# A change to a kernel

A Trainium2 kernel in Tile for eight cores. Each change is traced through the code before it is run; then its result is given, and at the end why.

## The inputs

From the reference program:

~~~python
kernel_name = 'mk_decoder_preln_d1_seqx_r8_2e1750'
~~~

The reference program's inputs, by name, type and shape, before any split over the cores:

~~~text
x: bfloat16 [16, 128, 256]
ctx_512: bfloat16 [16, 128, 64]
L0_attn_Wq: bfloat16 [256, 256]
L0_attn_Wk: bfloat16 [256, 64]
L0_attn_Wv: bfloat16 [256, 64]
L0_attn_Wo: bfloat16 [256, 256]
L0_attn_bo: bfloat16 [256]
L0_xattn_q_norm_w: bfloat16 [256]
L0_xattn_k_norm_w: bfloat16 [64]
L0_xattn_w_out: bfloat16 [256, 256]
L0_ffn_router_w: bfloat16 [256, 8]
L0_ffn_w1: bfloat16 [8, 256, 1024]
L0_ffn_w2: bfloat16 [8, 512, 256]
L0_ffn_w_gate: bfloat16 [256, 1024]
L0_ffn_w_up: bfloat16 [256, 1024]
L0_ffn_w_down: bfloat16 [1024, 256]
~~~

## The kernel

This version passes the check below.

~~~python
import numpy as np
import ml_dtypes
import concourse.bass as bass
import concourse.tile as tile
from concourse import mybir
F32 = mybir.dt.float32
BF16 = mybir.dt.bfloat16
F16 = mybir.dt.float16
U32 = mybir.dt.uint32
ACTF = mybir.ActivationFunctionType
ALU = mybir.AluOpType
EPS = 1e-5
GRP = [list(range(8))]
def input_shard_spec():
    ax = ("core_a", "core_b", "hbm")
    return {"x": (ax, None, None), "ctx_512": (ax, None, None)}
def _rope_tables():
    inv = (1.0 / np.float32(10000.0) ** (np.arange(0, 16, 2, dtype=np.float32) / np.float32(16))).astype(np.float32)
    fr = np.outer(np.arange(128, dtype=np.float32), inv).astype(np.float32)
    emb = np.concatenate([fr, fr], -1)
    return np.cos(emb).astype(np.float32), np.sin(emb).astype(np.float32)
def kernel(tc: tile.TileContext, ins: dict, outs: list) -> None:
    nc = tc.nc
    bf = ml_dtypes.bfloat16
    cos, sin = _rope_tables()
    k_i = np.arange(128)[:, None]
    q_i = np.arange(128)[None, :]
    mask = np.where(k_i <= q_i, 0.0, -1e30).astype(np.float32)
    c_bf = np.concatenate([np.eye(128, dtype=np.float32), np.tile(mask, (1, 4))], 1).astype(bf)
    c_f = np.concatenate([cos, sin, np.tile(np.arange(8, dtype=np.float32)[None], (128, 1))], 1).astype(np.float32)
    cbf_d = nc.inline_tensor(c_bf, name="cbf")
    c16_d = nc.inline_tensor(np.eye(128, dtype=np.float16), name="c16")
    cf_d = nc.inline_tensor(c_f, name="cf")
    out = outs[0]
    with (
        tc.sbuf_pool(name="w", bufs=1) as wp,
        tc.sbuf_pool(name="s", bufs=4) as sp,
        tc.sbuf_pool(name="a", bufs=2) as ap,
        tc.psum_pool(name="pr", bufs=1) as ppr,
        tc.psum_pool(name="pb", bufs=6) as pb,
    ):
        x_sb = [wp.tile([128, 256], BF16, name=f"x_sb{b}") for b in range(2)]
        nc.sync.dma_start(out=x_sb[0][:], in_=ins["x"][0, :, :])
        ident16 = wp.tile([128, 128], F16, name="ident16")
        nc.scalar.dma_start(out=ident16[:], in_=c16_d[:, :])
        nc.sync.dma_start(out=x_sb[1][:], in_=ins["x"][1, :, :])
        wq0 = wp.tile([128, 2, 256], BF16, name="wq0")
        wk0 = wp.tile([128, 2, 64], BF16, name="wk0")
        wv = wp.tile([128, 2, 64], BF16, name="wv")
        nc.scalar.dma_start(out=wq0[:], in_=ins["L0_attn_Wq"].rearrange("(c p) n -> p c n", p=128))
        nc.sync.dma_start(out=wk0[:], in_=ins["L0_attn_Wk"].rearrange("(c p) n -> p c n", p=128))
        cbf = wp.tile([128, 640], BF16, name="cbf_sb")
        nc.scalar.dma_start(out=cbf[:], in_=cbf_d[:, :])
        nc.sync.dma_start(out=wv[:], in_=ins["L0_attn_Wv"].rearrange("(c p) n -> p c n", p=128))
        bo = wp.tile([1, 256], BF16, name="bo")
        nc.scalar.dma_start(out=bo[:], in_=ins["L0_attn_bo"][:].unsqueeze(0))
        ctx = wp.tile([128, 2, 64], BF16, name="ctx")
        nc.gpsimd.dma_start(out=ctx[:], in_=ins["ctx_512"].rearrange("b t c -> t b c"))
        cf = wp.tile([128, 40], F32, name="cf_sb")
        nc.gpsimd.dma_start(out=cf[:], in_=cf_d[:, :])
        qw = wp.tile([128, 256], BF16, name="qw")
        kw = wp.tile([128, 64], BF16, name="kw")
        nc.gpsimd.dma_start(out=kw[:], in_=ins["L0_xattn_k_norm_w"][:].partition_broadcast(128))
        nc.gpsimd.dma_start(out=qw[:], in_=ins["L0_xattn_q_norm_w"][:].partition_broadcast(128))
        wo = wp.tile([128, 2, 256], BF16, name="wo")
        nc.sync.dma_start(out=wo[:], in_=ins["L0_attn_Wo"].rearrange("(c p) n -> p c n", p=128))
        wx = wp.tile([128, 2, 256], BF16, name="wx")
        nc.sync.dma_start(out=wx[:], in_=ins["L0_xattn_w_out"].rearrange("(c p) n -> p c n", p=128))
        rw = wp.tile([128, 2, 8], BF16, name="rw")
        nc.sync.dma_start(out=rw[:], in_=ins["L0_ffn_router_w"].rearrange("(c p) n -> p c n", p=128))
        wg = wp.tile([128, 2, 1024], BF16, name="wg")
        wu = wp.tile([128, 2, 1024], BF16, name="wu")
        wd = wp.tile([128, 8, 256], BF16, name="wd")
        nc.sync.dma_start(out=wg[:], in_=ins["L0_ffn_w_gate"].rearrange("(c p) n -> p c n", p=128))
        nc.sync.dma_start(out=wu[:], in_=ins["L0_ffn_w_up"].rearrange("(c p) n -> p c n", p=128))
        nc.sync.dma_start(out=wd[:], in_=ins["L0_ffn_w_down"].rearrange("(c p) n -> p c n", p=128))
        w1 = []
        w2 = []
        for e in range(8):
            t1 = wp.tile([128, 2, 1024], BF16, name=f"w1_{e}")
            t2 = wp.tile([128, 4, 256], BF16, name=f"w2_{e}")
            nc.sync.dma_start(out=t1[:], in_=ins["L0_ffn_w1"][e, :, :].rearrange("(c p) n -> p c n", p=128))
            nc.sync.dma_start(out=t2[:], in_=ins["L0_ffn_w2"][e, :, :].rearrange("(c p) n -> p c n", p=128))
            w1.append(t1)
            w2.append(t2)
        ident = cbf[:, 0:128]
        maskb = cbf[:, 128:640]
        cos_t = cf[:, 0:16]
        sin_t = cf[:, 16:32]
        iota8 = cf[:, 32:40]
        mhalf = wp.tile([128, 1], F32, name="mhalf")
        nc.gpsimd.memset(mhalf[:], -0.5)
        ones1 = wp.tile([1, 128], BF16, name="ones1")
        nc.gpsimd.memset(ones1[:], 1.0)
        wq = wp.tile([128, 2, 4, 4, 32], BF16, name="wq")
        wk = wp.tile([128, 2, 4, 32], BF16, name="wk")
        nc.vector.memset(wq[:], 0.0)
        nc.vector.memset(wk[:], 0.0)
        va = []
        vx = []
        for b in range(2):
            t = wp.tile([128, 4, 17], F16, name=f"va{b}")
            nc.gpsimd.memset(t[:, :, 16:17], 1.0)
            va.append(t)
            t = wp.tile([128, 4, 17], BF16, name=f"vx{b}")
            nc.gpsimd.memset(t[:, :, 16:17], 1.0)
            vx.append(t)
        nc.vector.tensor_copy(
            wk[:, :, :, 0:16].rearrange("p c g d -> p (c g) d"), wk0[:].rearrange("p c (g d) -> p (c g) d", g=4)
        )
        for kc in range(2):
            nc.scalar.copy(wq[:, kc, :, :, 0:16], wq0[:, kc, :].rearrange("p (g s d) -> p s g d", g=4, s=4))
        res = [ppr.tile([128, 256], F32, name=f"res{b}") for b in range(2)]
        cs = wp.tile([128, 4, 4, 2, 16], F16, name="cs")
        wxT = wp.tile([128, 2, 256], BF16, name="wxT")
        kxT = [wp.tile([128, 128], F16, name=f"kxT{b}") for b in range(2)]
        def layernorm(src, dst, c_eps):
            st = sp.tile([128, 6], F32, name="st")
            mv = sp.tile([128, 2], F32, name="mv")
            rs = sp.tile([128, 1], F32, name="rs")
            nc.vector.bn_stats(st[:], src)
            nc.vector.bn_aggr(mv[:], st[:])
            nc.gpsimd.tensor_scalar(rs[:], mv[:, 1:2], c_eps, None, op0=ALU.add)
            nc.gpsimd.tensor_tensor(rs[:], rs[:], mhalf[:], op=ALU.pow)
            nc.vector.tensor_scalar(dst, src, mv[:, 0:1], rs[:], op0=ALU.subtract, op1=ALU.mult)
        def setup_k():
            ksq = wp.tile([128, 2, 64], F32, name="ksq")
            kss = wp.tile([128, 2], F32, name="kss")
            krs = wp.tile([128, 2], F32, name="krs")
            for b in range(2):
                nc.vector.scalar_tensor_tensor(
                    ksq[:, b, :],
                    ctx[:, b, :],
                    1.0 / 64,
                    ctx[:, b, :],
                    op0=ALU.mult,
                    op1=ALU.mult,
                    accum_out=kss[:, b : b + 1],
                )
            nc.gpsimd.tensor_scalar(kss[:], kss[:], EPS, None, op0=ALU.add)
            nc.gpsimd.tensor_tensor(krs[:], kss[:], mhalf[:].to_broadcast([128, 2]), op=ALU.pow)
            for b in range(2):
                t = wp.tile([128, 64], F32, name=f"kkw{b}")
                nc.gpsimd.tensor_scalar(t[:], ctx[:, b, :], krs[:, b : b + 1], None, op0=ALU.mult)
                nc.gpsimd.tensor_tensor(t[:], t[:], kw[:], op=ALU.mult)
                c = wp.tile([128, 4, 16], F32, name=f"kc{b}")
                s = wp.tile([128, 4, 16], F32, name=f"ks{b}")
                tv = t[:].rearrange("p (g d) -> p g d", g=4)
                nc.gpsimd.tensor_tensor(c[:], tv, cos_t.unsqueeze(1).to_broadcast([128, 4, 16]), op=ALU.mult)
                nc.gpsimd.tensor_tensor(s[:], tv, sin_t.unsqueeze(1).to_broadcast([128, 4, 16]), op=ALU.mult)
                kx = wp.tile([128, 4, 32], F16, name=f"kx{b}")
                nc.gpsimd.tensor_tensor(kx[:, :, 0:8], c[:, :, 0:8], s[:, :, 8:16], op=ALU.subtract)
                nc.gpsimd.tensor_tensor(kx[:, :, 8:16], c[:, :, 8:16], s[:, :, 0:8], op=ALU.add)
                nc.gpsimd.tensor_copy(kx[:, :, 16:24], kx[:, :, 8:16])
                nc.gpsimd.tensor_tensor(kx[:, :, 24:32], s[:, :, 8:16], c[:, :, 0:8], op=ALU.subtract)
                nc.gpsimd.tensor_copy(vx[b][:, :, 0:16], ctx[:, b, :].rearrange("p (g d) -> p g d", g=4))
                tp = pb.tile([128, 128], F16, name="tp", tag="b")
                nc.tensor.transpose(tp[:], kx[:].rearrange("p g d -> p (g d)"), ident16[:])
                nc.vector.tensor_copy(kxT[b][:], tp[:])
            qw_v = qw[:].rearrange("p (g s d) -> p s g d", g=4, s=4)
            for j, tab in enumerate((cos_t, sin_t)):
                nc.gpsimd.tensor_tensor(
                    cs[:, :, :, j, :], qw_v, tab.unsqueeze(1).unsqueeze(1).to_broadcast([128, 4, 4, 16]), op=ALU.mult
                )
            tp = pb.tile([128, 2, 256], BF16, name="tp", tag="b")
            for kc in range(2):
                for oc in range(2):
                    nc.tensor.transpose(
                        tp[:, kc, oc * 128 : (oc + 1) * 128], wx[:, oc, kc * 128 : (kc + 1) * 128], ident
                    )
            nc.scalar.copy(wxT[:], tp[:])
        def attend(qT, kT, kp, v, scale, wmat, b):
            P = ap.tile([128, 4, 512], F16, name="P")
            scs = []
            for g in range(4):
                sc = pb.tile([128, 512], F32, name="sc", tag="b")
                nc.tensor.matmul(sc[:], ident, maskb, start=True, stop=False)
                scs.append(sc)
                if g % 2 == 1:
                    for j in (g - 1, g):
                        nc.tensor.matmul(
                            scs[j][:],
                            kT[32 * j : 32 * j + kp, :],
                            qT[32 * j : 32 * j + kp, :, :].rearrange("p s q -> p (s q)"),
                            start=False,
                            stop=True,
                            tile_position=(32 * j, 0),
                        )
                        nc.scalar.activation(P[:, j, :], scs[j][:], ACTF.Exp, scale=scale)
                    yield
            o = pb.tile([128, 16, 17], F32, name="o", tag="b")
            rd = ap.tile([128, 16], F32, name="rd")
            cx = ap.tile([128, 16, 16], F16, name="cx")
            for h in range(16):
                g, s = h // 4, h % 4
                nc.tensor.matmul(o[:, h, :], P[:, g, s * 128 : (s + 1) * 128], v[:, g, :], start=True, stop=True)
            nc.vector.reciprocal(rd[:], o[:, :, 16])
            nc.vector.tensor_tensor(cx[:], o[:, :, 0:16], rd[:].unsqueeze(2).to_broadcast([128, 16, 16]), op=ALU.mult)
            tp = pb.tile([128, 2, 128], F16, name="tp", tag="b")
            for kc in range(2):
                nc.tensor.transpose(
                    tp[:, kc, :], cx[:, kc * 8 : kc * 8 + 8, :].rearrange("p h d -> p (h d)"), ident16[:]
                )
            cxT = ap.tile([128, 2, 128], F16, name="cxT")
            nc.vector.tensor_copy(cxT[:], tp[:])
            for kc in range(2):
                nc.tensor.matmul(res[b][:], cxT[:, kc, :], wmat[:, kc, :], start=False, stop=False, skip_group_check=True)
            yield
        xT3 = [wp.tile([128, 2, 128], F16, name=f"xT3_{b}") for b in range(2)]
        G = [wp.tile([128, 8], F32, name=f"G{b}") for b in range(2)]
        def attention(b):
            xn = ap.tile([128, 256], F16, name="xn")
            layernorm(x_sb[b][:], xn[:], EPS)
            tp = pb.tile([128, 2, 128], F16, name="tp", tag="b")
            for kc in range(2):
                nc.tensor.transpose(tp[:, kc, :], xn[:, kc * 128 : (kc + 1) * 128], ident16[:])
            xnT = ap.tile([128, 2, 128], F16, name="xnT")
            nc.vector.tensor_copy(xnT[:], tp[:])
            yield
            kv = pb.tile([128, 192], F32, name="kv", tag="b")
            for kc in range(2):
                nc.tensor.matmul(
                    kv[:, 0:128],
                    wk[:, kc, :, :].rearrange("p g d -> p (g d)"),
                    xnT[:, kc, :],
                    start=(kc == 0),
                    stop=(kc == 1),
                )
            kT = ap.tile([128, 128], F16, name="kT")
            nc.vector.tensor_copy(kT[:], kv[:, 0:128])
            qp = pb.tile([128, 4, 128], F32, name="qp", tag="b")
            for s in range(4):
                for kc in range(2):
                    nc.tensor.matmul(
                        qp[:, s, :],
                        wq[:, kc, s, :, :].rearrange("p g d -> p (g d)"),
                        xnT[:, kc, :],
                        start=(kc == 0),
                        stop=(kc == 1),
                    )
            qT = ap.tile([128, 4, 128], F16, name="qT")
            nc.scalar.copy(qT[:], qp[:])
            vp = pb.tile([128, 64], F32, name="vp", tag="b")
            for kc in range(2):
                nc.tensor.matmul(vp[:], xnT[:, kc, :], wv[:, kc, :], start=(kc == 0), stop=(kc == 1))
            nc.vector.tensor_copy(va[b][:, :, 0:16], vp[:].rearrange("p (g d) -> p g d", g=4))
            nc.tensor.matmul(res[b][:], ident, x_sb[b][:], start=True, stop=False, skip_group_check=True)
            nc.tensor.matmul(res[b][:], ones1[:], bo[:], start=False, stop=False, skip_group_check=True)
            yield
            yield from attend(qT, kT, 16, va[b], 0.25, wo, b)
            c2 = EPS * EPS / (1 + EPS)
            xn = ap.tile([128, 256], F16, name="xn")
            layernorm(res[b][:], xn[:], c2)
            ab = ap.tile([128, 4, 4, 2, 16], F16, name="ab")
            xv = xn[:].rearrange("p (g s d) -> p s g d", g=4, s=4)
            for j in range(2):
                nc.vector.tensor_tensor(ab[:, :, :, j, :], xv, cs[:, :, :, j, :], op=ALU.mult)
            yield
            tp = pb.tile([128, 4, 128], F16, name="tp", tag="b")
            for s in range(4):
                nc.tensor.transpose(tp[:, s, :], ab[:, s, :, :, :].rearrange("p g j d -> p (g j d)"), ident16[:])
            qT = ap.tile([128, 4, 128], F16, name="qT")
            nc.vector.tensor_copy(qT[:], tp[:])
            yield
            yield from attend(qT, kxT[b], 32, vx[b], 0.25 * (1 + EPS) ** -0.5, wxT, b)
            xn = ap.tile([128, 256], F16, name="xn")
            layernorm(res[b][:], xn[:], EPS)
            tp = pb.tile([128, 2, 128], F16, name="tp", tag="b")
            for kc in range(2):
                nc.tensor.transpose(tp[:, kc, :], xn[:, kc * 128 : (kc + 1) * 128], ident16[:])
            nc.vector.tensor_copy(xT3[b][:], tp[:])
            yield
        def route(b):
            lp = pb.tile([128, 8], F32, name="lp", tag="b")
            for kc in range(2):
                nc.tensor.matmul(lp[:], xT3[b][:, kc, :], rw[:, kc, :], start=(kc == 0), stop=(kc == 1))
            lg = sp.tile([128, 8], F32, name="lg")
            nc.vector.tensor_copy(lg[:], lp[:])
            m8 = sp.tile([128, 8], F32, name="m8")
            i8 = sp.tile([128, 8], U32, name="i8")
            nc.vector.max(m8[:], lg[:])
            nc.vector.max_index(i8[:], m8[:], lg[:])
            i8f = sp.tile([128, 2], F32, name="i8f")
            nc.gpsimd.tensor_copy(i8f[:], i8[:, 0:2])
            d = sp.tile([128, 1], F32, name="d")
            nc.gpsimd.tensor_sub(d[:], m8[:, 0:1], m8[:, 1:2])
            th = sp.tile([128, 1], F32, name="th")
            nc.scalar.activation(th[:], d[:], ACTF.Tanh, scale=0.5)
            s12 = sp.tile([128, 2], F32, name="s12")
            nc.gpsimd.tensor_scalar(s12[:, 0:1], th[:], 0.5, 0.5, op0=ALU.mult, op1=ALU.add)
            nc.gpsimd.tensor_scalar(s12[:, 1:2], th[:], -0.5, 0.5, op0=ALU.mult, op1=ALU.add)
            g1 = sp.tile([128, 8], F32, name="g1")
            g2 = sp.tile([128, 8], F32, name="g2")
            nc.gpsimd.tensor_scalar(g1[:], iota8, i8f[:, 0:1], s12[:, 0:1], op0=ALU.is_equal, op1=ALU.mult)
            nc.gpsimd.tensor_scalar(g2[:], iota8, i8f[:, 1:2], s12[:, 1:2], op0=ALU.is_equal, op1=ALU.mult)
            nc.gpsimd.tensor_add(G[b][:], g1[:], g2[:])
        def glu(fg, fu, b):
            gp = pb.tile([128, 4, 128], F32, name="gp", tag="b")
            up = pb.tile([128, 4, 128], F32, name="up", tag="b")
            for pt, fn in ((gp, fg), (up, fu)):
                for c in range(4):
                    for kc in range(2):
                        nc.tensor.matmul(pt[:, c, :], fn(c, kc), xT3[b][:, kc, :], start=(kc == 0), stop=(kc == 1))
            sg = ap.tile([128, 4, 128], BF16, name="sg")
            nc.scalar.activation(sg[:], gp[:], ACTF.Silu)
            hT = ap.tile([128, 4, 128], BF16, name="hT")
            nc.vector.tensor_tensor(hT[:], sg[:], up[:], op=ALU.mult)
            return hT
        mine = [wp.tile([128, 256], BF16, name=f"mine{b}") for b in range(2)]
        acc = [wp.tile([128, 256], F32, name=f"acc{b}") for b in range(2)]
        def moe(b):
            for half in range(2):
                o = half * 512
                hT = glu(
                    lambda c, kc: wg[:, kc, o + c * 128 : o + (c + 1) * 128],
                    lambda c, kc: wu[:, kc, o + c * 128 : o + (c + 1) * 128],
                    b,
                )
                for c in range(4):
                    nc.tensor.matmul(
                        res[b][:],
                        hT[:, c, :],
                        wd[:, half * 4 + c, :],
                        start=False,
                        stop=(half == 1 and c == 3),
                        skip_group_check=True,
                    )
                if half == 0:
                    route(b)
            nc.scalar.copy(acc[b][:], res[b][:])
            for e in range(8):
                hT = glu(
                    lambda c, kc: w1[e][:, kc, c * 128 : (c + 1) * 128],
                    lambda c, kc: w1[e][:, kc, 512 + c * 128 : 512 + (c + 1) * 128],
                    b,
                )
                y = pb.tile([128, 256], F32, name="y", tag="b")
                for c in range(4):
                    nc.tensor.matmul(y[:], hT[:, c, :], w2[e][:, c, :], start=(c == 0), stop=(c == 3))
                dst = mine[b] if e == 7 else acc[b]
                nc.vector.scalar_tensor_tensor(
                    dst[:], y[:], G[b][:, e : e + 1], acc[b][:], op0=ALU.mult, op1=ALU.add
                )
        a0 = attention(0)
        a1 = attention(1)
        next(a0)
        next(a1)
        setup_k()
        done = False
        while True:
            r0 = next(a0, "end")
            r1 = next(a1, "end")
            if r0 == "end" and r1 == "end":
                break
        every = [wp.tile([128, 8, 256], BF16, name=f"every{b}") for b in range(2)]
        out_v = out.rearrange("(r b) t c -> b t r c", b=2)
        for b in range(2):
            moe(b)
            with tc.collective(replica_groups=GRP, shared_outs=[every[b][:]], sems=1) as cc:
                (recv,) = cc.sems
                inc = cc.remote_dma_broadcast_einops(
                    every[b][:], mine[b][:], remote_sem=recv, repeat="R p f -> S p R f"
                )
                cc.wait_inc(recv, inc, acquire=[every[b][:]])
            nc.sync.dma_start(out=out_v[b], in_=every[b][:])
~~~

## The check

Each version is built for the chip and then run in the instruction-level simulator with its race detector on. The run must end, and the outputs must be finite and agree with the reference within bounds. A version can fail by a data race, a semaphore race, a deadlock, NaN or inf, wrong values, a read of memory that it has not written, or a refusal by the build. The simulator fills memory that was never written with NaN and refuses most reads of bytes that still belong to an earlier tile. Tile gives a tile its slot at its first write; tiles of one tag take their slots in the order in which the code first writes them, while other ready work may be reordered; a deadlock over slots is found when the kernel is built.

## Change 1, to the kernel above

~~~diff
--- before.py
+++ after.py
@@ -40,81 +40,72 @@
         tc.psum_pool(name="pb", bufs=6) as pb,
     ):
         x_sb = [wp.tile([128, 256], BF16, name=f"x_sb{b}") for b in range(2)]
-        nc.sync.dma_start(out=x_sb[0][:], in_=ins["x"][0, :, :])
         ident16 = wp.tile([128, 128], F16, name="ident16")
-        nc.scalar.dma_start(out=ident16[:], in_=c16_d[:, :])
-        nc.sync.dma_start(out=x_sb[1][:], in_=ins["x"][1, :, :])
         wq0 = wp.tile([128, 2, 256], BF16, name="wq0")
         wk0 = wp.tile([128, 2, 64], BF16, name="wk0")
         wv = wp.tile([128, 2, 64], BF16, name="wv")
-        nc.scalar.dma_start(out=wq0[:], in_=ins["L0_attn_Wq"].rearrange("(c p) n -> p c n", p=128))
-        nc.sync.dma_start(out=wk0[:], in_=ins["L0_attn_Wk"].rearrange("(c p) n -> p c n", p=128))
         cbf = wp.tile([128, 640], BF16, name="cbf_sb")
-        nc.scalar.dma_start(out=cbf[:], in_=cbf_d[:, :])
-        nc.sync.dma_start(out=wv[:], in_=ins["L0_attn_Wv"].rearrange("(c p) n -> p c n", p=128))
         bo = wp.tile([1, 256], BF16, name="bo")
-        nc.scalar.dma_start(out=bo[:], in_=ins["L0_attn_bo"][:].unsqueeze(0))
         ctx = wp.tile([128, 2, 64], BF16, name="ctx")
-        nc.gpsimd.dma_start(out=ctx[:], in_=ins["ctx_512"].rearrange("b t c -> t b c"))
         cf = wp.tile([128, 40], F32, name="cf_sb")
-        nc.gpsimd.dma_start(out=cf[:], in_=cf_d[:, :])
         qw = wp.tile([128, 256], BF16, name="qw")
         kw = wp.tile([128, 64], BF16, name="kw")
-        nc.gpsimd.dma_start(out=kw[:], in_=ins["L0_xattn_k_norm_w"][:].partition_broadcast(128))
-        nc.gpsimd.dma_start(out=qw[:], in_=ins["L0_xattn_q_norm_w"][:].partition_broadcast(128))
         wo = wp.tile([128, 2, 256], BF16, name="wo")
-        nc.sync.dma_start(out=wo[:], in_=ins["L0_attn_Wo"].rearrange("(c p) n -> p c n", p=128))
         wx = wp.tile([128, 2, 256], BF16, name="wx")
-        nc.sync.dma_start(out=wx[:], in_=ins["L0_xattn_w_out"].rearrange("(c p) n -> p c n", p=128))
         rw = wp.tile([128, 2, 8], BF16, name="rw")
-        nc.sync.dma_start(out=rw[:], in_=ins["L0_ffn_router_w"].rearrange("(c p) n -> p c n", p=128))
         wg = wp.tile([128, 2, 1024], BF16, name="wg")
         wu = wp.tile([128, 2, 1024], BF16, name="wu")
         wd = wp.tile([128, 8, 256], BF16, name="wd")
-        nc.sync.dma_start(out=wg[:], in_=ins["L0_ffn_w_gate"].rearrange("(c p) n -> p c n", p=128))
-        nc.sync.dma_start(out=wu[:], in_=ins["L0_ffn_w_up"].rearrange("(c p) n -> p c n", p=128))
-        nc.sync.dma_start(out=wd[:], in_=ins["L0_ffn_w_down"].rearrange("(c p) n -> p c n", p=128))
-        w1 = []
-        w2 = []
+        w1 = [wp.tile([128, 2, 1024], BF16, name=f"w1_{e}") for e in range(8)]
+        w2 = [wp.tile([128, 4, 256], BF16, name=f"w2_{e}") for e in range(8)]
+        wq = wp.tile([128, 2, 4, 4, 32], BF16, name="wq")
+        wk = wp.tile([128, 2, 4, 32], BF16, name="wk")
+        mhalf = wp.tile([128, 1], F32, name="mhalf")
+        ones1 = wp.tile([1, 128], BF16, name="ones1")
+        va = [wp.tile([128, 4, 17], F16, name=f"va{b}") for b in range(2)]
+        vx = [wp.tile([128, 4, 17], BF16, name=f"vx{b}") for b in range(2)]
+        def rows(ap):
+            return ap.rearrange("(c p) n -> p c n", p=128)
+        nc.sync.dma_start(out=x_sb[0][:], in_=ins["x"][0, :, :])
+        nc.scalar.dma_start(out=cbf[:], in_=cbf_d[:, :])
+        nc.sync.dma_start(out=x_sb[1][:], in_=ins["x"][1, :, :])
+        nc.scalar.dma_start(out=ident16[:], in_=c16_d[:, :])
+        nc.sync.dma_start(out=wk0[:], in_=rows(ins["L0_attn_Wk"]))
+        nc.scalar.dma_start(out=wq0[:], in_=rows(ins["L0_attn_Wq"]))
+        nc.sync.dma_start(out=wv[:], in_=rows(ins["L0_attn_Wv"]))
+        nc.gpsimd.dma_start(out=ctx[:], in_=ins["ctx_512"].rearrange("b t c -> t b c"))
+        nc.gpsimd.dma_start(out=kw[:], in_=ins["L0_xattn_k_norm_w"][:].partition_broadcast(128))
+        nc.sync.dma_start(out=cf[:], in_=cf_d[:, :])
+        nc.sync.dma_start(out=qw[:], in_=ins["L0_xattn_q_norm_w"][:].partition_broadcast(128))
+        nc.sync.dma_start(out=bo[:], in_=ins["L0_attn_bo"][:].unsqueeze(0))
+        nc.sync.dma_start(out=wo[:], in_=rows(ins["L0_attn_Wo"]))
+        nc.sync.dma_start(out=wx[:], in_=rows(ins["L0_xattn_w_out"]))
+        nc.sync.dma_start(out=rw[:], in_=rows(ins["L0_ffn_router_w"]))
+        nc.sync.dma_start(out=wg[:], in_=rows(ins["L0_ffn_w_gate"]))
+        nc.sync.dma_start(out=wu[:], in_=rows(ins["L0_ffn_w_up"]))
+        nc.sync.dma_start(out=wd[:], in_=rows(ins["L0_ffn_w_down"]))
         for e in range(8):
-            t1 = wp.tile([128, 2, 1024], BF16, name=f"w1_{e}")
-            t2 = wp.tile([128, 4, 256], BF16, name=f"w2_{e}")
-            nc.sync.dma_start(out=t1[:], in_=ins["L0_ffn_w1"][e, :, :].rearrange("(c p) n -> p c n", p=128))
-            nc.sync.dma_start(out=t2[:], in_=ins["L0_ffn_w2"][e, :, :].rearrange("(c p) n -> p c n", p=128))
-            w1.append(t1)
-            w2.append(t2)
+            nc.sync.dma_start(out=w1[e][:], in_=rows(ins["L0_ffn_w1"][e, :, :]))
+            nc.sync.dma_start(out=w2[e][:], in_=rows(ins["L0_ffn_w2"][e, :, :]))
         ident = cbf[:, 0:128]
         maskb = cbf[:, 128:640]
         cos_t = cf[:, 0:16]
         sin_t = cf[:, 16:32]
         iota8 = cf[:, 32:40]
-        mhalf = wp.tile([128, 1], F32, name="mhalf")
+        nc.vector.memset(wk[:], 0.0)
+        nc.vector.memset(wq[:], 0.0)
         nc.gpsimd.memset(mhalf[:], -0.5)
-        ones1 = wp.tile([1, 128], BF16, name="ones1")
         nc.gpsimd.memset(ones1[:], 1.0)
-        wq = wp.tile([128, 2, 4, 4, 32], BF16, name="wq")
-        wk = wp.tile([128, 2, 4, 32], BF16, name="wk")
-        nc.vector.memset(wq[:], 0.0)
-        nc.vector.memset(wk[:], 0.0)
-        va = []
-        vx = []
         for b in range(2):
-            t = wp.tile([128, 4, 17], F16, name=f"va{b}")
-            nc.gpsimd.memset(t[:, :, 16:17], 1.0)
-            va.append(t)
-            t = wp.tile([128, 4, 17], BF16, name=f"vx{b}")
-            nc.gpsimd.memset(t[:, :, 16:17], 1.0)
-            vx.append(t)
-        nc.vector.tensor_copy(
-            wk[:, :, :, 0:16].rearrange("p c g d -> p (c g) d"), wk0[:].rearrange("p c (g d) -> p (c g) d", g=4)
-        )
-        for kc in range(2):
-            nc.scalar.copy(wq[:, kc, :, :, 0:16], wq0[:, kc, :].rearrange("p (g s d) -> p s g d", g=4, s=4))
+            nc.gpsimd.memset(va[b][:, :, 16:17], 1.0)
+            nc.gpsimd.memset(vx[b][:, :, 16:17], 1.0)
         res = [ppr.tile([128, 256], F32, name=f"res{b}") for b in range(2)]
         cs = wp.tile([128, 4, 4, 2, 16], F16, name="cs")
         wxT = wp.tile([128, 2, 256], BF16, name="wxT")
         kxT = [wp.tile([128, 128], F16, name=f"kxT{b}") for b in range(2)]
-        def layernorm(src, dst, c_eps):
+        ksc = wp.tile([128, 2], F32, name="ksc")
+        kx = wp.tile([128, 2, 4, 32], F16, name="kx")
+        def stats(src, c_eps):
             st = sp.tile([128, 6], F32, name="st")
             mv = sp.tile([128, 2], F32, name="mv")
             rs = sp.tile([128, 1], F32, name="rs")
@@ -122,11 +113,20 @@
             nc.vector.bn_aggr(mv[:], st[:])
             nc.gpsimd.tensor_scalar(rs[:], mv[:, 1:2], c_eps, None, op0=ALU.add)
             nc.gpsimd.tensor_tensor(rs[:], rs[:], mhalf[:], op=ALU.pow)
-            nc.vector.tensor_scalar(dst, src, mv[:, 0:1], rs[:], op0=ALU.subtract, op1=ALU.mult)
-        def setup_k():
+            return mv, rs
+        def normed(src, mv, rs):
+            xn = ap.tile([128, 256], F16, name="xn")
+            nc.vector.tensor_scalar(xn[:], src, mv[:, 0:1], rs[:], op0=ALU.subtract, op1=ALU.mult)
+            return xn
+        def pad_weights():
+            nc.vector.tensor_copy(
+                wk[:, :, :, 0:16].rearrange("p c g d -> p (c g) d"), wk0[:].rearrange("p c (g d) -> p (c g) d", g=4)
+            )
+            for kc in range(2):
+                nc.scalar.copy(wq[:, kc, :, :, 0:16], wq0[:, kc, :].rearrange("p (g s d) -> p s g d", g=4, s=4))
+        def setup_k_pool():
             ksq = wp.tile([128, 2, 64], F32, name="ksq")
             kss = wp.tile([128, 2], F32, name="kss")
-            krs = wp.tile([128, 2], F32, name="krs")
             for b in range(2):
                 nc.vector.scalar_tensor_tensor(
                     ksq[:, b, :],
@@ -137,57 +137,69 @@
                     op1=ALU.mult,
                     accum_out=kss[:, b : b + 1],
                 )
+            t = wp.tile([128, 2, 64], F32, name="kkw")
+            c = wp.tile([128, 8, 16], F32, name="kc")
+            s = wp.tile([128, 8, 16], F32, name="ks")
+            nc.gpsimd.tensor_tensor(t[:], ctx[:], kw[:].unsqueeze(1).to_broadcast([128, 2, 64]), op=ALU.mult)
+            tv = t[:].rearrange("p b (g d) -> p (b g) d", g=4)
+            nc.gpsimd.tensor_tensor(c[:], tv, cos_t.unsqueeze(1).to_broadcast([128, 8, 16]), op=ALU.mult)
+            nc.gpsimd.tensor_tensor(s[:], tv, sin_t.unsqueeze(1).to_broadcast([128, 8, 16]), op=ALU.mult)
+            kv = kx[:].rearrange("p b g d -> p (b g) d")
+            nc.gpsimd.tensor_tensor(kv[:, :, 0:8], c[:, :, 0:8], s[:, :, 8:16], op=ALU.subtract)
+            nc.gpsimd.tensor_tensor(kv[:, :, 8:16], c[:, :, 8:16], s[:, :, 0:8], op=ALU.add)
+            nc.gpsimd.tensor_tensor(kv[:, :, 16:24], c[:, :, 8:16], s[:, :, 0:8], op=ALU.add)
+            nc.gpsimd.tensor_tensor(kv[:, :, 24:32], s[:, :, 8:16], c[:, :, 0:8], op=ALU.subtract)
             nc.gpsimd.tensor_scalar(kss[:], kss[:], EPS, None, op0=ALU.add)
-            nc.gpsimd.tensor_tensor(krs[:], kss[:], mhalf[:].to_broadcast([128, 2]), op=ALU.pow)
+            nc.gpsimd.tensor_tensor(ksc[:], kss[:], mhalf[:].to_broadcast([128, 2]), op=ALU.pow)
+            nc.gpsimd.tensor_scalar(ksc[:], ksc[:], 0.25 * (1 + EPS) ** -0.5, None, op0=ALU.mult)
             for b in range(2):
-                t = wp.tile([128, 64], F32, name=f"kkw{b}")
-                nc.gpsimd.tensor_scalar(t[:], ctx[:, b, :], krs[:, b : b + 1], None, op0=ALU.mult)
-                nc.gpsimd.tensor_tensor(t[:], t[:], kw[:], op=ALU.mult)
-                c = wp.tile([128, 4, 16], F32, name=f"kc{b}")
-                s = wp.tile([128, 4, 16], F32, name=f"ks{b}")
-                tv = t[:].rearrange("p (g d) -> p g d", g=4)
-                nc.gpsimd.tensor_tensor(c[:], tv, cos_t.unsqueeze(1).to_broadcast([128, 4, 16]), op=ALU.mult)
-                nc.gpsimd.tensor_tensor(s[:], tv, sin_t.unsqueeze(1).to_broadcast([128, 4, 16]), op=ALU.mult)
-                kx = wp.tile([128, 4, 32], F16, name=f"kx{b}")
-                nc.gpsimd.tensor_tensor(kx[:, :, 0:8], c[:, :, 0:8], s[:, :, 8:16], op=ALU.subtract)
-                nc.gpsimd.tensor_tensor(kx[:, :, 8:16], c[:, :, 8:16], s[:, :, 0:8], op=ALU.add)
-                nc.gpsimd.tensor_copy(kx[:, :, 16:24], kx[:, :, 8:16])
-                nc.gpsimd.tensor_tensor(kx[:, :, 24:32], s[:, :, 8:16], c[:, :, 0:8], op=ALU.subtract)
                 nc.gpsimd.tensor_copy(vx[b][:, :, 0:16], ctx[:, b, :].rearrange("p (g d) -> p g d", g=4))
-                tp = pb.tile([128, 128], F16, name="tp", tag="b")
-                nc.tensor.transpose(tp[:], kx[:].rearrange("p g d -> p (g d)"), ident16[:])
-                nc.vector.tensor_copy(kxT[b][:], tp[:])
+        def setup_cs():
             qw_v = qw[:].rearrange("p (g s d) -> p s g d", g=4, s=4)
             for j, tab in enumerate((cos_t, sin_t)):
-                nc.gpsimd.tensor_tensor(
+                nc.vector.tensor_tensor(
                     cs[:, :, :, j, :], qw_v, tab.unsqueeze(1).unsqueeze(1).to_broadcast([128, 4, 4, 16]), op=ALU.mult
                 )
+        def setup_pe():
+            for b in range(2):
+                tp = pb.tile([128, 128], F16, name="tp", tag="b")
+                nc.tensor.transpose(tp[:], kx[:, b, :, :].rearrange("p g d -> p (g d)"), ident16[:])
+                nc.vector.tensor_copy(kxT[b][:], tp[:])
             tp = pb.tile([128, 2, 256], BF16, name="tp", tag="b")
             for kc in range(2):
                 for oc in range(2):
                     nc.tensor.transpose(
                         tp[:, kc, oc * 128 : (oc + 1) * 128], wx[:, oc, kc * 128 : (kc + 1) * 128], ident
                     )
-            nc.scalar.copy(wxT[:], tp[:])
-        def attend(qT, kT, kp, v, scale, wmat, b):
-            P = ap.tile([128, 4, 512], F16, name="P")
+            nc.vector.tensor_copy(wxT[:], tp[:])
+        def masks():
             scs = []
             for g in range(4):
                 sc = pb.tile([128, 512], F32, name="sc", tag="b")
                 nc.tensor.matmul(sc[:], ident, maskb, start=True, stop=False)
                 scs.append(sc)
-                if g % 2 == 1:
-                    for j in (g - 1, g):
-                        nc.tensor.matmul(
-                            scs[j][:],
-                            kT[32 * j : 32 * j + kp, :],
-                            qT[32 * j : 32 * j + kp, :, :].rearrange("p s q -> p (s q)"),
-                            start=False,
-                            stop=True,
-                            tile_position=(32 * j, 0),
-                        )
-                        nc.scalar.activation(P[:, j, :], scs[j][:], ACTF.Exp, scale=scale)
-                    yield
+            return scs
+        def transp(xn):
+            tp = pb.tile([128, 2, 128], F16, name="tp", tag="b")
+            for kc in range(2):
+                nc.tensor.transpose(tp[:, kc, :], xn[:, kc * 128 : (kc + 1) * 128], ident16[:])
+            return tp
+        def attend(scs, qT, kT, kp, v, scale, wmat, b):
+            P = ap.tile([128, 4, 512], F16, name="P")
+            if scs is None:
+                scs = masks()
+            for j in range(4):
+                nc.tensor.matmul(
+                    scs[j][:],
+                    kT[32 * j : 32 * j + kp, :],
+                    qT[32 * j : 32 * j + kp, :, :].rearrange("p s q -> p (s q)"),
+                    start=False,
+                    stop=True,
+                    tile_position=(32 * j, 0),
+                )
+            for j in range(4):
+                nc.scalar.activation(P[:, j, :], scs[j][:], ACTF.Exp, scale=scale)
+            yield
             o = pb.tile([128, 16, 17], F32, name="o", tag="b")
             rd = ap.tile([128, 16], F32, name="rd")
             cx = ap.tile([128, 16, 16], F16, name="cx")
@@ -196,27 +208,25 @@
                 nc.tensor.matmul(o[:, h, :], P[:, g, s * 128 : (s + 1) * 128], v[:, g, :], start=True, stop=True)
             nc.vector.reciprocal(rd[:], o[:, :, 16])
             nc.vector.tensor_tensor(cx[:], o[:, :, 0:16], rd[:].unsqueeze(2).to_broadcast([128, 16, 16]), op=ALU.mult)
-            tp = pb.tile([128, 2, 128], F16, name="tp", tag="b")
-            for kc in range(2):
-                nc.tensor.transpose(
-                    tp[:, kc, :], cx[:, kc * 8 : kc * 8 + 8, :].rearrange("p h d -> p (h d)"), ident16[:]
-                )
+            yield
+            tp = transp(cx[:].rearrange("p h d -> p (h d)"))
             cxT = ap.tile([128, 2, 128], F16, name="cxT")
             nc.vector.tensor_copy(cxT[:], tp[:])
             for kc in range(2):
                 nc.tensor.matmul(res[b][:], cxT[:, kc, :], wmat[:, kc, :], start=False, stop=False, skip_group_check=True)
-            yield
         xT3 = [wp.tile([128, 2, 128], F16, name=f"xT3_{b}") for b in range(2)]
         G = [wp.tile([128, 8], F32, name=f"G{b}") for b in range(2)]
         def attention(b):
-            xn = ap.tile([128, 256], F16, name="xn")
-            layernorm(x_sb[b][:], xn[:], EPS)
-            tp = pb.tile([128, 2, 128], F16, name="tp", tag="b")
-            for kc in range(2):
-                nc.tensor.transpose(tp[:, kc, :], xn[:, kc * 128 : (kc + 1) * 128], ident16[:])
+            scs = masks() if b == 0 else None
+            mv, rs = stats(x_sb[b][:], EPS)
+            yield
+            xn = normed(x_sb[b][:], mv, rs)
+            tp = transp(xn)
+            yield
             xnT = ap.tile([128, 2, 128], F16, name="xnT")
             nc.vector.tensor_copy(xnT[:], tp[:])
-            yield
+            if b == 0:
+                pad_weights()
             kv = pb.tile([128, 192], F32, name="kv", tag="b")
             for kc in range(2):
                 nc.tensor.matmul(
@@ -226,8 +236,6 @@
                     start=(kc == 0),
                     stop=(kc == 1),
                 )
-            kT = ap.tile([128, 128], F16, name="kT")
-            nc.vector.tensor_copy(kT[:], kv[:, 0:128])
             qp = pb.tile([128, 4, 128], F32, name="qp", tag="b")
             for s in range(4):
                 for kc in range(2):
@@ -238,19 +246,21 @@
                         start=(kc == 0),
                         stop=(kc == 1),
                     )
+            for kc in range(2):
+                nc.tensor.matmul(kv[:, 128:192], xnT[:, kc, :], wv[:, kc, :], start=(kc == 0), stop=(kc == 1))
+            kT = ap.tile([128, 128], F16, name="kT")
+            nc.vector.tensor_copy(kT[:], kv[:, 0:128])
             qT = ap.tile([128, 4, 128], F16, name="qT")
             nc.scalar.copy(qT[:], qp[:])
-            vp = pb.tile([128, 64], F32, name="vp", tag="b")
-            for kc in range(2):
-                nc.tensor.matmul(vp[:], xnT[:, kc, :], wv[:, kc, :], start=(kc == 0), stop=(kc == 1))
-            nc.vector.tensor_copy(va[b][:, :, 0:16], vp[:].rearrange("p (g d) -> p g d", g=4))
+            nc.vector.tensor_copy(va[b][:, :, 0:16], kv[:, 128:192].rearrange("p (g d) -> p g d", g=4))
+            yield
             nc.tensor.matmul(res[b][:], ident, x_sb[b][:], start=True, stop=False, skip_group_check=True)
             nc.tensor.matmul(res[b][:], ones1[:], bo[:], start=False, stop=False, skip_group_check=True)
-            yield
-            yield from attend(qT, kT, 16, va[b], 0.25, wo, b)
+            yield from attend(scs, qT, kT, 16, va[b], 0.25, wo, b)
             c2 = EPS * EPS / (1 + EPS)
-            xn = ap.tile([128, 256], F16, name="xn")
-            layernorm(res[b][:], xn[:], c2)
+            mv, rs = stats(res[b][:], c2)
+            yield
+            xn = normed(res[b][:], mv, rs)
             ab = ap.tile([128, 4, 4, 2, 16], F16, name="ab")
             xv = xn[:].rearrange("p (g s d) -> p s g d", g=4, s=4)
             for j in range(2):
@@ -262,15 +272,13 @@
             qT = ap.tile([128, 4, 128], F16, name="qT")
             nc.vector.tensor_copy(qT[:], tp[:])
             yield
-            yield from attend(qT, kxT[b], 32, vx[b], 0.25 * (1 + EPS) ** -0.5, wxT, b)
-            xn = ap.tile([128, 256], F16, name="xn")
-            layernorm(res[b][:], xn[:], EPS)
-            tp = pb.tile([128, 2, 128], F16, name="tp", tag="b")
-            for kc in range(2):
-                nc.tensor.transpose(tp[:, kc, :], xn[:, kc * 128 : (kc + 1) * 128], ident16[:])
+            yield from attend(None, qT, kxT[b], 32, vx[b], ksc[:, b : b + 1], wxT, b)
+            mv, rs = stats(res[b][:], EPS)
+            yield
+            xn = normed(res[b][:], mv, rs)
+            tp = transp(xn)
             nc.vector.tensor_copy(xT3[b][:], tp[:])
-            yield
-        def route(b):
+        def route_pe(b):
             lp = pb.tile([128, 8], F32, name="lp", tag="b")
             for kc in range(2):
                 nc.tensor.matmul(lp[:], xT3[b][:, kc, :], rw[:, kc, :], start=(kc == 0), stop=(kc == 1))
@@ -284,6 +292,8 @@
             nc.gpsimd.tensor_copy(i8f[:], i8[:, 0:2])
             d = sp.tile([128, 1], F32, name="d")
             nc.gpsimd.tensor_sub(d[:], m8[:, 0:1], m8[:, 1:2])
+            return i8f, d
+        def route_end(b, i8f, d):
             th = sp.tile([128, 1], F32, name="th")
             nc.scalar.activation(th[:], d[:], ACTF.Tanh, scale=0.5)
             s12 = sp.tile([128, 2], F32, name="s12")
@@ -294,7 +304,24 @@
             nc.gpsimd.tensor_scalar(g1[:], iota8, i8f[:, 0:1], s12[:, 0:1], op0=ALU.is_equal, op1=ALU.mult)
             nc.gpsimd.tensor_scalar(g2[:], iota8, i8f[:, 1:2], s12[:, 1:2], op0=ALU.is_equal, op1=ALU.mult)
             nc.gpsimd.tensor_add(G[b][:], g1[:], g2[:])
-        def glu(fg, fu, b):
+        mine = [wp.tile([128, 256], BF16, name=f"mine{b}") for b in range(2)]
+        acc = [wp.tile([128, 256], F32, name=f"acc{b}") for b in range(2)]
+        def weights(u):
+            if u < 2:
+                o = u * 512
+                return (
+                    lambda c, kc: wg[:, kc, o + c * 128 : o + (c + 1) * 128],
+                    lambda c, kc: wu[:, kc, o + c * 128 : o + (c + 1) * 128],
+                    lambda c: wd[:, u * 4 + c, :],
+                )
+            e = u - 2
+            return (
+                lambda c, kc: w1[e][:, kc, c * 128 : (c + 1) * 128],
+                lambda c, kc: w1[e][:, kc, 512 + c * 128 : 512 + (c + 1) * 128],
+                lambda c: w2[e][:, c, :],
+            )
+        def glu(b, u):
+            fg, fu, _ = weights(u)
             gp = pb.tile([128, 4, 128], F32, name="gp", tag="b")
             up = pb.tile([128, 4, 128], F32, name="up", tag="b")
             for pt, fn in ((gp, fg), (up, fu)):
@@ -306,56 +333,25 @@
             hT = ap.tile([128, 4, 128], BF16, name="hT")
             nc.vector.tensor_tensor(hT[:], sg[:], up[:], op=ALU.mult)
             return hT
-        mine = [wp.tile([128, 256], BF16, name=f"mine{b}") for b in range(2)]
-        acc = [wp.tile([128, 256], F32, name=f"acc{b}") for b in range(2)]
-        def moe(b):
-            for half in range(2):
-                o = half * 512
-                hT = glu(
-                    lambda c, kc: wg[:, kc, o + c * 128 : o + (c + 1) * 128],
-                    lambda c, kc: wu[:, kc, o + c * 128 : o + (c + 1) * 128],
-                    b,
-                )
+        def down(b, u, hT):
+            _, _, fd = weights(u)
+            if u < 2:
                 for c in range(4):
                     nc.tensor.matmul(
-                        res[b][:],
-                        hT[:, c, :],
-                        wd[:, half * 4 + c, :],
-                        start=False,
-                        stop=(half == 1 and c == 3),
-                        skip_group_check=True,
+                        res[b][:], hT[:, c, :], fd(c), start=False, stop=(u == 1 and c == 3), skip_group_check=True
                     )
-                if half == 0:
-                    route(b)
-            nc.scalar.copy(acc[b][:], res[b][:])
-            for e in range(8):
-                hT = glu(
-                    lambda c, kc: w1[e][:, kc, c * 128 : (c + 1) * 128],
-                    lambda c, kc: w1[e][:, kc, 512 + c * 128 : 512 + (c + 1) * 128],
-                    b,
-                )
-                y = pb.tile([128, 256], F32, name="y", tag="b")
-                for c in range(4):
-                    nc.tensor.matmul(y[:], hT[:, c, :], w2[e][:, c, :], start=(c == 0), stop=(c == 3))
-                dst = mine[b] if e == 7 else acc[b]
-                nc.vector.scalar_tensor_tensor(
-                    dst[:], y[:], G[b][:, e : e + 1], acc[b][:], op0=ALU.mult, op1=ALU.add
-                )
-        a0 = attention(0)
-        a1 = attention(1)
-        next(a0)
-        next(a1)
-        setup_k()
-        done = False
-        while True:
-            r0 = next(a0, "end")
-            r1 = next(a1, "end")
-            if r0 == "end" and r1 == "end":
-                break
+                if u == 1:
+                    nc.scalar.copy(acc[b][:], res[b][:])
+                return
+            e = u - 2
+            y = pb.tile([128, 256], F32, name="y", tag="b")
+            for c in range(4):
+                nc.tensor.matmul(y[:], hT[:, c, :], fd(c), start=(c == 0), stop=(c == 3))
+            dst = mine[b] if e == 7 else acc[b]
+            nc.vector.scalar_tensor_tensor(dst[:], y[:], G[b][:, e : e + 1], acc[b][:], op0=ALU.mult, op1=ALU.add)
         every = [wp.tile([128, 8, 256], BF16, name=f"every{b}") for b in range(2)]
         out_v = out.rearrange("(r b) t c -> b t r c", b=2)
-        for b in range(2):
-            moe(b)
+        def send(b):
             with tc.collective(replica_groups=GRP, shared_outs=[every[b][:]], sems=1) as cc:
                 (recv,) = cc.sems
                 inc = cc.remote_dma_broadcast_einops(
@@ -363,3 +359,43 @@
                 )
                 cc.wait_inc(recv, inc, acquire=[every[b][:]])
             nc.sync.dma_start(out=out_v[b], in_=every[b][:])
+        ET = mybir.EngineType
+        with tc.manual_schedule(engines={ET.PE, ET.Activation, ET.DVE, ET.Pool}):
+            a0 = attention(0)
+            a1 = attention(1)
+            step = 0
+            d0 = d1 = False
+            while not d0:
+                d0 = next(a0, "end") == "end"
+                if not d0:
+                    d1 = next(a1, "end") == "end"
+                step += 1
+                if step == 2:
+                    setup_k_pool()
+                if step == 3:
+                    setup_cs()
+                if step == 5:
+                    setup_pe()
+            rt = route_pe(0)
+            pend = None
+            for u in range(20):
+                b, w = divmod(u, 10)
+                if u == 1:
+                    route_end(0, *rt)
+                hT = glu(b, w)
+                if not d1:
+                    while next(a1, "end") != "end":
+                        break
+                    else:
+                        d1 = True
+                        rt = route_pe(1)
+                if u == 4:
+                    assert d1
+                    route_end(1, *rt)
+                if pend is not None:
+                    down(*pend)
+                pend = (b, w, hT)
+                if u == 11:
+                    send(0)
+            down(*pend)
+            send(1)
~~~

### Trace

1. The diff, in order.
- Loads: tiles declared first, DMAs reordered, `cf`, `qw` and `bo` moved to the sync queue. `w1`, `w2`, `va`, `vx` become list comprehensions. `rows` is a helper.
- `ksc` [128,2] and `kx` [128,2,4,32] are new SBUF tiles.
- `layernorm` is split into `stats` and `normed`; weight padding moves into `pad_weights`.
- `setup_k` becomes `setup_k_pool`, `setup_cs`, `setup_pe` (three `tp` tiles, tag "b"); the key norm moves into the Exp scale `ksc`.
- `masks()` writes four `sc` tiles (tag "b"); `transp` writes one `tp` (tag "b").
- `attend` takes `scs`, issues four score matmuls, then four Exps.
- `attention`: batch 0 calls `masks()` at once; the V product moves into `kv[:, 128:192]`, after `qp`.
- `route` is split into `route_pe` and `route_end`; `moe` becomes `glu`, `down` and a loop of 20 units.
- The driver is wrapped in `tc.manual_schedule(engines={ET.PE, ET.Activation, ET.DVE, ET.Pool})`.

2. Loads and names. Is any tile read before its writer? `ident` and `maskb` are views of `cbf`, loaded by the scalar DMA. `wk` and `wq` get their zero memsets before `pad_weights` copies the 16 real columns of each 32. `va` and `vx` get column 16 from memset, columns 0:16 from copies. `iota8` comes from `cf`. Every read has a writer earlier in the code under the same name.

3. Keys. `kv[:, :, 16:24]` repeats the formula of 8:16, and 24:32 is `s[8:16] - c[0:8]`, as before. The norm factor is left out of `kx`. Scores have keys on partitions, so `ksc[:, b : b + 1]`, a [128,1] fp32 scale, multiplies each key's row in Exp; the Trainium skill's ScalarE page allows a per-partition scale. The mask value stays finite, since with `EPS` the factor is at most about 316 * 0.25 = 79. GpSimd operands are all SBUF. The algebra holds.

4. `kv` bank sharing. Does the V group's `start` at columns 128:192 damage K? K's two matmuls are both issued before it. The Trainium skill's PSUM page says `first_mm` clears bits over the bank, not data, so K's finished columns survive and V starts by overwriting. The same page's warning concerns a group still open, and K's group is closed. The values are sound.

5. PSUM space. `pr` has `res0` and `res1`, one bank each; `pb` has six. That is eight banks of 2 KiB, the full 16 KiB per partition. An `sc` is 512 * 4 = 2048 bytes and `qp` likewise 2048, one bank each. The total fits, but six slots are all that tag "b" has.

6. Slots of tag "b" at the first driver trips.
- Step 1, `a0`: `scs = masks() if b == 0 else None` writes `sc` 0..3: four slots. Their last readers are the Exps in `attend`, reached in `a0`'s fourth advance. `a1` takes none.
- Step 2, `a0`: `tp = transp(xn)` takes slot five. `a1`: the same takes slot six. Both yield before their readers.
- Step 3, `a0`: `nc.vector.tensor_copy(xnT[:], tp[:])` reads batch 0's `tp`, which frees slot five. `pad_weights` follows. `kv` takes slot five. Then `qp`'s first matmul needs a slot.
Holders at that point: four `sc`, batch 1's `tp`, and `kv`. None is free.

7. Which of these can be released before `qp`? The question is whether a reader of one of them can precede `qp` in engine order.
- `sc`: their score matmuls stand on PE after `qp`, and need `qT`, which `nc.scalar.copy(qT[:], qp[:])` makes from `qp`. Not available.
- `kv`: its last reader is the copy into `va[b]`, which reads `kv[:, 128:192]`; those matmuls stand on PE after the `qp` matmuls. Not available.
- Batch 1's `tp`: its only reader is `a1`'s `xnT` copy on DVE. In code order that stands in `a1`'s third advance, after `a0`'s `kT` copy and `va` copy on DVE.
With DVE listed in `manual_schedule` and kept in written order, that `xnT` copy follows `a0`'s `va` copy. The `va` copy waits for the V matmuls, which follow `qp` on PE, and `qp` waits for the `tp` slot. The ring closes: `qp` -> slot of `tp`(1) -> `xnT`(1) on DVE -> `va`(0) on DVE -> V matmuls on PE -> `qp`.

8. Does anything cut the ring? It could be cut if DVE's order were free, so that `xnT`(1) could go early: that copy needs only batch 1's transposes. The old code left such freedom, having no manual schedule, and its batch 0 held no masks then. The new block names PE, DVE, Activation and Pool, which by its name fixes their order as written. How the builder carries out that call is not printed; the written order is the plain reading.

9. The unit loop, routing. Count `attention`'s yields: stats 1, transp 2, kv 3, Exp 4, cx 5, stats 6, ab 7, qT 8, Exp 9, cx 10, stats 11, then the end at advance 12. In driver trip 12 `a0` ends, `d0` is true, and `a1` is not advanced; it stands at 11. `rt = route_pe(0)` follows. At u = 0, `if not d1:` calls `next(a1, "end")`, which ends; the `while` condition is false, so its `else` runs: `d1 = True` and `rt = route_pe(1)`. At u = 1, `route_end(0, *rt)` receives batch 1's `i8f` and `d`, and writes them into `G[0]`. At u = 4 `route_end(1, *rt)` uses the same pair. So batch 0's expert gates would be batch 1's: a finite, wrong result, on any schedule that reaches it.

10. The rest of the loop. `down` lags `glu` by one, so two `hT` tiles are live in a pool of two buffers. The unit at u = 10 runs `down(0, 9)`, which writes `mine[0]`; `send(0)` is called at u = 11, after it. `G[0]` is written at u = 1 and first read by `down(0, 2)` at u = 3; `G[1]` is written at u = 4. Those orders hold.

11. Weighing. There are two faults. The gate mix-up of step 9 would give wrong values, but only in a run. The slot ring of steps 6 and 7 is met earlier, at the third driver trip, and is found when the kernel is built. If the named engines keep written order, the build should stop on a deadlock over the six "b" slots; were the order free, wrong values would follow. A pass looks excluded either way, and the deadlock comes first.

Verdict before the run: it deadlocks (chance of passing: 2 in 100).

### Result

The version deadlocked.

~~~text
concourse.bass_interp.DeadlockException: Deadlock detected!
Tile qp_272 (needed by I-273, InstMatmult from kernel.py::242) is waiting for a slot of tag 'b' of pool 'pb' (bufs=6); all of that tag's slots are held by kv_269, sc_213, sc_215, sc_217, sc_219, tp_242.
If the tiles on a line above must be live at the same time, raise bufs= for their tag or give some of them another tag.
Core 0, ins I-274, InstMatmult from kernel.py::242 deadlocked waiting for instruction I-273, InstMatmult from kernel.py::242 to start in instruction I-274
Core 0, ins I-275, InstMatmult from kernel.py::242 deadlocked waiting for instruction I-274, InstMatmult from kernel.py::242 to start in instruction I-275
Core 0, ins I-279, InstMatmult from kernel.py::242 deadlocked waiting for instruction I-274, InstMatmult from kernels/tile_own_c
~~~

## Trying a fix

Steps 6 and 7 found this: `qp_272`, needed by I-273, lacks a slot while `sc_213`, `sc_215`, `sc_217`, `sc_219`, `tp_242` and `kv_269` fill bufs=6. `tp_242` must be read before `qp`. Step 9's single `rt` also needs one entry per batch. The message's last line is cut.

~~~diff
--- before.py
+++ after.py
@@ -223,7 +223,7 @@
             xn = normed(x_sb[b][:], mv, rs)
             tp = transp(xn)
-            yield
             xnT = ap.tile([128, 2, 128], F16, name="xnT")
             nc.vector.tensor_copy(xnT[:], tp[:])
+            yield
             if b == 0:
                 pad_weights()
@@ -377,10 +377,10 @@
                 if step == 5:
                     setup_pe()
-            rt = route_pe(0)
+            rt = [route_pe(0)]
             pend = None
             for u in range(20):
                 b, w = divmod(u, 10)
                 if u == 1:
-                    route_end(0, *rt)
+                    route_end(0, *rt[0])
                 hT = glu(b, w)
                 if not d1:
@@ -389,8 +389,8 @@
                     else:
                         d1 = True
-                        rt = route_pe(1)
+                        rt.append(route_pe(1))
                 if u == 4:
                     assert d1
-                    route_end(1, *rt)
+                    route_end(1, *rt[1])
                 if pend is not None:
                     down(*pend)
~~~

Both `xnT` copies now precede the third trip, so `qp` finds four `sc` and `kv` and takes the sixth slot. In written order tag "b" never exceeds six afterwards. The two `xnT` tiles live across the yield fill their two buffers exactly. Each batch gets its own routing pair. What remains unproven is the collective inside `manual_schedule` and a fault that the deadlock hid; a pass is likely. Chance of passing: 83 in 100.

The patched version passed the check.

The pass shows that the slot ring is gone and that the new order hid no further fault the check can see; the patched version was not run on a chip. The patch cures the deadlock. It gives up some spacing: batch 0's `xnT` copy now precedes batch 1's `normed` on DVE. "`tp_242` must be read before `qp`" is too strong: V matmuls and `kv` copies before `qp` would also free a slot. The `rt` hunks had no run of their own.

## Why change 1 failed

A tile's first write needs a free slot. Under written order the last reader of some holder must therefore not stand behind that write, directly or through another engine's queue. The rule follows from the check's account of slots and from the order that `manual_schedule` gives PE and DVE. Before the change no masks were taken early and no manual schedule held a reader back. The second fault has its own rule: a value kept for a later call needs one name or one entry per batch when the next batch's value is made before that call.

On a chip. The build stops while the instructions are being ordered, so no program exists and nothing reaches a chip.

The trace in hindsight. Steps 6 and 7 decided it, and they hold. Step 8 took it from the name that `manual_schedule` fixes written order; the message supports that reading, since batch 1's `tp` and `kv` are still held although the V matmuls and batch 1's `xnT` copy need nothing from `qp`.

The second fault, in step 9, recounts correctly: `a1` has yielded eleven times and ends at u = 0, so `rt` is overwritten before `route_end(0, *rt)`. Its wrong values were never run, because the build stopped first. The patched version keeps one entry of `rt` per batch.

To carry over. When a change takes tiles early and puts engines under a manual schedule, count the live slots of the tag at each first write. For each holder, check whether its last reader depends on the instruction that waits, through data or through the written order of some engine; for at least one holder no reader may. A reader that only comes later in the code, on an engine that can still reach it, does no harm.
